# A change to a kernel

A Trainium2 kernel in raw Bass. Each change is traced through the code before it is run; then its result is given, and at the end why.

## The inputs

From the reference program:

~~~python
kernel_name = 'mk_adj_ffn_d1_adj_r2_59a5ae'
_drawn_inputs = setup_inputs
def setup_inputs(seed: int=0):
    np.random.seed(seed)
    _w = jnp.asarray
    def _rec_inputs():
        import jax
        import jax.numpy as jnp
        _gk = jax.random.key(seed)
        x = 7.22e-05 + 1 * jax.random.normal(jax.random.fold_in(_gk, 1), (32, 256, 256), jnp.float32)
        _a = jax.random.bernoulli(jax.random.fold_in(_gk, 2), 0.0625, (256, 256))
        _af = _a.astype(jnp.float32)
        adj = _af
        return (x, adj)
    x, adj = _rec_inputs()
    def _L0_gnn_setup():
        import jax, jax.numpy as jnp
        import numpy as np
        B, N, D = (8, 1024, 256)
        key = jax.random.key(seed)
        k1, k2, k3, k4, k5 = jax.random.split(key, 5)
        neuron_states = jax.random.normal(k1, (B, N, D), dtype=jnp.float32)
        adjacency = jax.random.randint(k2, (N, N), 0, 2).astype(jnp.float32)
        scale = 1.0 / np.sqrt(D)
        Wq = jax.random.normal(k3, (D, D), dtype=jnp.float32) * scale
        Wk = jax.random.normal(k4, (D, D), dtype=jnp.float32) * scale
        Wv = jax.random.normal(k5, (D, D), dtype=jnp.float32) * scale
        return {'neuron_states': neuron_states, 'adjacency': adjacency, 'Wq': Wq, 'Wk': Wk, 'Wv': Wv}
    _L0_gnn_all = _L0_gnn_setup()
    _L0_gnn_in = {k: v for k, v in _L0_gnn_all.items() if k in ('Wq', 'Wk', 'Wv')}
    del _L0_gnn_all
    def _L0_ffn_setup():
        import jax, jax.numpy as jnp
        import numpy as np
        D_MODEL = 256
        NUM_EXPERTS = 8
        TOP_K = 2
        FFN_MULT = 2
        HIDDEN = FFN_MULT * D_MODEL
        BATCH, SEQ = (4, 1024)
        key = jax.random.key(seed)
        k_x, k_g, k_bg, k_w1, k_w3, k_w2 = jax.random.split(key, 6)
        sd = 1.0 / np.sqrt(D_MODEL).astype(np.float32)
        sh = 1.0 / np.sqrt(HIDDEN).astype(np.float32)
        return {'x': jax.random.normal(k_x, (BATCH, SEQ, D_MODEL), dtype=jnp.float32), 'Wg': jax.random.normal(k_g, (D_MODEL, NUM_EXPERTS), dtype=jnp.float32) * sd, 'bg': jax.random.normal(k_bg, (NUM_EXPERTS,), dtype=jnp.float32) * 0.01, 'W1': jax.random.normal(k_w1, (NUM_EXPERTS, D_MODEL, HIDDEN), dtype=jnp.float32) * sd, 'W3': jax.random.normal(k_w3, (NUM_EXPERTS, D_MODEL, HIDDEN), dtype=jnp.float32) * sd, 'W2': jax.random.normal(k_w2, (NUM_EXPERTS, HIDDEN, D_MODEL), dtype=jnp.float32) * sh}
    _L0_ffn_all = _L0_ffn_setup()
    _L0_ffn_in = {k: v for k, v in _L0_ffn_all.items() if k in ('Wg', 'bg', 'W1', 'W3', 'W2')}
    del _L0_ffn_all
    return {'x': x, 'adj': adj, 'L0_gnn_Wq': _L0_gnn_in['Wq'], 'L0_gnn_Wk': _L0_gnn_in['Wk'], 'L0_gnn_Wv': _L0_gnn_in['Wv'], 'L0_ffn_Wg': _L0_ffn_in['Wg'], 'L0_ffn_bg': _L0_ffn_in['bg'], 'L0_ffn_W1': _L0_ffn_in['W1'], 'L0_ffn_W3': _L0_ffn_in['W3'], 'L0_ffn_W2': _L0_ffn_in['W2']}
def setup_inputs(seed=0):
    import zlib
    import numpy as np
    out = dict(_drawn_inputs(seed))
    spreads = {}
    factors = {'L0_ffn_bg': 2.983}
    for name, (base, spread) in spreads.items():
        noise = np.random.default_rng([zlib.crc32(name.encode()), seed]).standard_normal(out[name].shape)
        drawn = base * np.exp(spread * noise) if base else spread * noise
        out[name] = jnp.asarray(drawn.astype(out[name].dtype))
    for name, factor in factors.items():
        out[name] = (out[name] * factor).astype(out[name].dtype)
    return out
~~~

## The kernel

This version passes the check below. Parts that the changes do not touch are left out, as marked.

~~~python
from contextlib import ExitStack
import concourse.bass as bass
from concourse import mybir
ALU = mybir.AluOpType
ACT = mybir.ActivationFunctionType
F32 = mybir.dt.float32
F32R = mybir.dt.float32r
BF16 = mybir.dt.bfloat16
I32 = mybir.dt.int32
U32 = mybir.dt.uint32
AX_X = mybir.AxisListType.X
P = 128
EPS = 1e-5
TOP_K = 2
UNROLL = 4
class Index:
    def __init__(self, base, i=None, unroll=1):
        self.base, self.i, self.unroll = base, i, unroll
    def __add__(self, n):
        return Index(self.base + n, self.i, self.unroll)
    def __sub__(self, n):
        return self + (-n)
    def value(self, scale=1, plus=0):
        if self.i is None:
            return scale * self.base + plus
        return self.i * (scale * self.unroll) + (scale * self.base + plus)
    def before(self, ring=1):
        if self.i is None:
            return self.base // ring
        return self.i * (self.unroll // ring) + self.base // ring
    def place(self, ring):
        return self.base % ring
    def within(self, n):
        return self.i is not None or 0 <= self.base < n
def steps(eng, first, last, rolled_first, rolled_last, unroll, body):
    for k in range(first, rolled_first):
        body(Index(k))
    count = (rolled_last - rolled_first + 1) // unroll
    with eng.Fori(0, count) as i:
        for u in range(unroll):
            body(Index(rolled_first + u, i, unroll))
    for k in range(rolled_first + count * unroll, last + 1):
        body(Index(k))
def wait(eng, sem, count):
    if isinstance(count, int):
        if count <= 0:
            return
    else:
        assert count.min_val > 0
    eng.wait_ge(sem, count)
def hold(eng, held):
    eng.sem_inc(held, 1)
def graph_and_experts(nc, x, adj, w_q, w_k, w_v, w_gate, b_gate, w_1, w_3, w_2, out):
    BATCHES, NODES, D = x.shape
    EXPERTS, _, HID = w_1.shape
    TOKENS = BATCHES * NODES
    NT = NODES // P
    DC = D // P
    HC = HID // P
    TILES = TOKENS // P
    SLOTS = (TOP_K * TOKENS + EXPERTS * (P - 1)) // P
    ROWS = EXPERTS * TILES + (SLOTS - TOP_K * TILES)
    SPARE = ROWS * P
    TABLE = SPARE + P
    assert DC == NT == 2 and HID <= 512 and SLOTS > P and TABLE % P == 0
    S2 = SLOTS - P
    WEIGHTS = DC * HID
    assert WEIGHTS == HC * D
    ctx = ExitStack()
    with ctx:
        def sem(name):
            return ctx.enter_context(nc.semaphore(name))
        def sems(name, n):
            return [sem(f"{name}{i}") for i in range(n)]
        bank = [ctx.enter_context(nc.psum_tensor(f"bank{i}", [P, 512], F32)) for i in range(8)]
        tables = [nc.dram_tensor(f"table{j}", (TABLE, 2), F32, kind="Internal").ap() for j in range(TOP_K * NT)]
        tokens_dram = nc.dram_tensor("tokens", (TOKENS + P, D), F32, kind="Internal").ap()
        ALIGN = 32
        first_byte = -(-nc.sbuf_base // ALIGN) * ALIGN
        class Area:
            def __init__(self, start, size):
                self.at, self.end = start, start + size
            def __call__(self, name, shape, dt=F32):
                n = mybir.dt.size(dt)
                for m in shape[1:]:
                    n *= m
                t = nc.alloc_sbuf_tensor_at(name, shape, dt, offset=self.at)
                self.at += -(-n // ALIGN) * ALIGN
                assert self.at <= self.end, (name, self.at - self.end)
                return t
        UP = EXPERTS * DC * HID * 4
        DOWN = EXPERTS * HC * D * 4
        LAST = DOWN // EXPERTS
        SLOT = (2 * D + 2 * DC * P + HID + 2 * HC * P + 2 * D) * 4
        up_area = Area(first_byte, 4 * UP)
        down_at = up_area.end
        slot_at = down_at + 2 * DOWN
        keep = Area(slot_at + SLOT, nc.sbuf_usable_end - slot_at - SLOT)
        def weights(name, area, n):
            hi = area(f"{name}_hi", [P, n], F32R)
            at = area.at
            lo = area(f"{name}_lo", [P, n], F32R)
            raw = Area(at, n * 4)(f"{name}_raw", [P, n])
            return hi, lo, raw
        up_hi, up_lo, up_raw = weights("up", up_area, 2 * UP // 4)
        w2_hi, w2_lo, w2_raw = weights("w2", Area(down_at, 2 * DOWN), DOWN // 4)
        area = Area(slot_at, SLOT)
        xg = area("xg", [P, 2, D])
        xgt_hi = area("xgt_hi", [P, DC, P], F32R)
        xgt_lo = area("xgt_lo", [P, DC, P], F32R)
        h = area("h", [P, HID])
        ht_hi = area("ht_hi", [P, HC, P], F32R)
        late_at = area.at
        ht_lo = area("ht_lo", [P, HC, P], F32R)
        y = area("y", [P, 2, D])
        area = Area(slot_at, late_at - slot_at)
        by_slot1 = area("by_slot1", [P, TOP_K * NT, P, 2])
        id_sum1 = area("id_sum1", [P, P])
        is_pad1 = area("is_pad1", [P, P])
        expert_f = area("expert_f", [1, SLOTS])
        slot_free = area("slot_free", [1, SLOTS])
        by_slot2 = Area(late_at, slot_at + SLOT - late_at)("by_slot2", [S2, TOP_K * NT, P, 2])
        area = Area(slot_at, late_at - slot_at)
        zero_rows = area("zero_rows", [P, D])
        blank = area("blank", [P, TABLE // P, 2])
        ER = 4
        ident = keep("ident", [P, P])
        ids = keep("ids", [P, SLOTS], U32)
        gates = keep("gates", [P, SLOTS])
        weights_at = keep("weights_at", [1, SLOTS], I32)
        gather_id = keep("gather_id", [P, 2], U32)
        scatter_id = keep("scatter_id", [P, 2], U32)
        first_free = keep("first_free", [P, EXPERTS])
        start_row = keep("start_row", [P, EXPERTS])
        entry = keep("entry", [P, ER, TOP_K, NT, 2])
        row_u = keep("row_u", [P, ER, TOP_K * NT], U32)
        id_sum2 = keep("id_sum2", [P, S2])
        is_pad2 = keep("is_pad2", [P, S2])
        pad_id = keep("pad_id", [P, 1])
        slot_no = keep("slot_no", [P, 2])
        all_ones = keep("all_ones", [P, EXPERTS])
        count_i = keep("count_i", [P, EXPERTS], I32)
        slots_i = keep("slots_i", [P, EXPERTS], I32)
        slots_of = keep("slots_of", [P, EXPERTS])
        slots_end = keep("slots_end", [P, EXPERTS])
        slot_gap = keep("slot_gap", [P, EXPERTS])
        past = keep("past", [P, 2, EXPERTS])
        skipped = keep("skipped", [P, 2, EXPERTS])
        table_row = keep("table_row", [P, 2])
        table_row_u = keep("table_row_u", [P, 2], U32)
        XR = 4
        small = Area(down_at, DOWN - LAST)
        x_in = small("x_in", [P, XR, NT, D])
        x1 = small("x1", [P, 2, NT, D])
        v = small("v", [P, NT, D])
        rel = small("rel", [P, NT, NODES])
        rel_sq = small("rel_sq", [P, NT, NODES])
        sq_sum = small("sq_sum", [P, NODES])
        adj_sb = small("adj_sb", [P, NT, NODES])
        wq_sb = small("wq_sb", [P, DC, D])
        wk_sb = small("wk_sb", [P, DC, D])
        wv_sb = small("wv_sb", [P, DC, D])
        area = Area(down_at + DOWN, DOWN - LAST)
        xn = area("xn", [P, 2, NT, D])
        xnt_hi = area("xnt_hi", [P, 2, DC, NODES], F32R)
        xnt_lo = area("xnt_lo", [P, 2, DC, NODES], F32R)
        g_hi = area("g_hi", [P, DC, NODES], F32R)
        g_lo = area("g_lo", [P, DC, NODES], F32R)
        at_hi = area("at_hi", [P, DC, D], F32R)
        at_lo = area("at_lo", [P, DC, D], F32R)
        wvt_hi = area("wvt_hi", [P, DC, D], F32R)
        wvt_lo = area("wvt_lo", [P, DC, D], F32R)
        half = small("half", [P, NT])
        part1 = small("part1", [P, NT, 6])
        mean1 = small("mean1", [P, 2, NT, 2])
        var1 = small("var1", [P, 2, NT])
        rstd1 = small("rstd1", [P, 2, NT])
        shift1 = small("shift1", [P, 2, NT])
        norm_sq = small("norm_sq", [P, NT])
        norm_inv = small("norm_inv", [P, NT])
        part2 = small("part2", [P, NT, 6])
        mean2 = small("mean2", [P, NT, 2])
        var2 = small("var2", [P, NT])
        rstd2 = small("rstd2", [P, NT])
        shift2 = small("shift2", [P, NT])
        ones_col = small("ones_col", [P, 1])
        area = Area(down_at + DOWN - LAST, LAST)
        xn2 = area("xn2", [P, 2, NT, D])
        area = Area(down_at + 2 * DOWN - LAST, LAST)
        xn2_t = area("xn2_t", [P, DC, NODES])
        wg_sb = area("wg_sb", [P, DC, EXPERTS])
        bg_sb = area("bg_sb", [P, EXPERTS])
        before = area("before", [P, P], BF16)
        ones = area("ones", [P, P], BF16)
        token_no = area("token_no", [P, TILES])
        expert_no = area("expert_no", [P, EXPERTS])
        spare_row = area("spare_row", [P, 1])
        logit = area("logit", [P, NT, EXPERTS])
        top = area("top", [P, NT, 8])
        top_at = area("top_at", [P, NT, 8], U32)
        top_no = area("top_no", [P, TOP_K, NT])
        chosen = area("chosen", [P, TOP_K, NT, EXPERTS])
        either = area("either", [P, NT, EXPERTS], BF16)
        margin = area("margin", [P, NT])
        rank = area("rank", [P, NT, EXPERTS])
        picked = area("picked", [P, TOP_K * NT, EXPERTS])
        row = area("row", [P, TOP_K * NT])
        held_dve = sem("held_dve")
        held_pool = sem("held_pool")
        x_loaded = sems("x_loaded", XR)
        graph_w_loaded = sem("graph_w_loaded")
        gate_w_loaded = sem("gate_w_loaded")
        up_loaded = sem("up_loaded")
        up_rest_loaded = sem("up_rest_loaded")
        down_loaded = sems("down_loaded", EXPERTS)
        up_hi_ready = sem("up_hi_ready")
        up_lo_ready = sem("up_lo_ready")
        down_hi_ready = sem("down_hi_ready")
        down_lo_ready = sem("down_lo_ready")
        adj_loaded = sem("adj_loaded")
        ident_zero = sem("ident_zero")
        ident_made = sem("ident_made")
        before_made = sem("before_made")
        iotas_made = sem("iotas_made")
        zeros_made = sem("zeros_made")
        consts_made = sem("consts_made")
        blank_made = sem("blank_made")
        blank_stored = sem("blank_stored")
        spare_stored = sem("spare_stored")
        a_done = sem("a_done")
        wvt_done = sem("wvt_done")
        a_hi_ready = sem("a_hi_ready")
# ... lines 233 to 284 left out
        entries_stored = sems("entries_stored", TOP_K * NT)
        plan = sem("plan")
        tablerow_ready = sem("tablerow_ready")
        experts_ready = sem("experts_ready")
# ... lines 289 to 316 left out
        RE = NT * EXPERTS
        logit_ps = bank[7][:, 0:RE].rearrange("p (t e) -> p t e", t=NT)
        rank_ps = bank[6][:, 64:64 + RE].rearrange("p (t e) -> p t e", t=NT)
        count_ps = bank[6][:, 64 + RE:64 + RE + EXPERTS]
        byslot1_ps = [bank[5 + c][:, 128:128 + P] for c in range(2)]
        byslot2_ps = [bank[6 + c][:, 256:256 + S2] for c in range(2)]
        up1_ps, up3_ps = bank[0], bank[1]
        ht_ps = bank[2][:, :].rearrange("p (c n) -> p c n", c=HC)
# ... lines 325 to 329 left out
        def batch_rows(rows, b):
            return rows[bass.ds(b.value(NT), NT), :, :].rearrange("t p d -> p t d")
        LAG = 6
        G_ROLL = (LAG + 3, LAG + 2 + (BATCHES - LAG - 4) // UNROLL * UNROLL)
        PIECE = 2 * EXPERTS * WEIGHTS // BATCHES
        assert PIECE * BATCHES == 2 * EXPERTS * WEIGHTS
        UP_FIRST, UP_SOON = 2 * EXPERTS - 6, 2
        assert UP_SOON < UP_FIRST and UP_SOON * WEIGHTS // PIECE - 1 + 5 < G_ROLL[0]
        def up_piece(u, t):
            return t[:, bass.ds(u.value(PIECE), PIECE)]
        def down_piece(e, *of):
            return [t[:, e * HC * D:(e + 1) * HC * D] for t in of]
        down_loads = {BATCHES + 2: range(0, 2), BATCHES + 3: range(2, 5), BATCHES + 4: range(5, EXPERTS - 1)}
        down_splits = {BATCHES + 3: range(0, 2)}
        def graph_steps(eng, body):
            steps(eng, 0, BATCHES - 1 + LAG, *G_ROLL, UNROLL, body)
        E_ROLL = (3, 3 + (SLOTS - 4) // UNROLL * UNROLL - 1)
        def expert_steps(eng, body):
            steps(eng, 0, SLOTS, *E_ROLL, UNROLL, body)
        block = ctx.enter_context(nc.Block())
        @block.sync
        def _(sp):
            def load_x(b):
                sp.dma_start(x_in[:, b.place(XR)], batch_rows(x_rows, b)).then_inc(x_loaded[b.place(XR)], 16)
            load_x(Index(0))
            for w, to in ((w_q, wq_sb), (w_k, wk_sb), (w_v, wv_sb)):
                sp.dma_start(to[:, :, :], w.rearrange("(c p) d -> p c d", p=P)).then_inc(graph_w_loaded, 16)
            sp.dma_start(adj_sb[:, :, :], adj.rearrange("(t p) n -> p t n", p=P)).then_inc(adj_loaded, 16)
            for b in range(1, XR):
                load_x(Index(b))
            sp.dma_start(wg_sb[:, :, :], w_gate.rearrange("(c p) e -> p c e", p=P)).then_inc(gate_w_loaded, 16)
            sp.dma_start(bg_sb[:, :], b_gate.partition_broadcast(P)).then_inc(gate_w_loaded, 16)
            sp.wait_ge(zeros_made, 1)
            sp.dma_start(token_rows[TILES], zero_rows[:, :]).then_inc(spare_stored, 16)
            sp.dma_start(out_rows[TILES], zero_rows[:, :]).then_inc(spare_stored, 16)
            sp.wait_ge(blank_made, 1)
            for table in tables:
                sp.dma_start(table.rearrange("(p j) c -> p j c", p=P), blank[:, :, :]).then_inc(blank_stored, 16)
            def load_up(n, loaded):
                sp.dma_start(up_raw[:, n * WEIGHTS:(n + 1) * WEIGHTS].rearrange("p (c n) -> p c n", c=DC),
                             (w_1, w_3)[n // EXPERTS][n % EXPERTS].rearrange("(c p) n -> p c n", p=P)) \
                    .then_inc(loaded, 16)
            up_rest = {3: range(UP_FIRST, UP_FIRST + 3), 4: range(UP_FIRST + 3, 2 * EXPERTS)}
            for n in range(UP_FIRST):
                load_up(n, up_loaded)
            def load_down(e):
                if e >= 2:
                    sp.wait_ge(down_loaded[e - 2], 16)
                (to,) = down_piece(e, w2_raw)
                sp.dma_start(to.rearrange("p (c n) -> p c n", c=HC),
                             w_2[e].rearrange("(c p) n -> p c n", p=P)).then_inc(down_loaded[e], 16)
            def step(k):
                b = k - 3
                if b.within(BATCHES):
                    wait(sp, x1_ready, b.value(NT, NT))
                    sp.dma_start(batch_rows(out_rows, b), x1[:, b.place(2)]).then_inc(x1_stored[b.place(2)], 16)
                nxt = k + 1
                if nxt.within(BATCHES) and (nxt.i is not None or nxt.base >= XR):
                    load_x(nxt)
                if k.i is None:
                    for n in up_rest.get(k.base, []):
                        load_up(n, up_rest_loaded)
                    for e in down_loads.get(k.base, []):
                        if e == 0:
                            sp.wait_ge(rel_done, BATCHES)
                        load_down(e)
                if b.within(BATCHES):
                    wait(sp, xn2_ready, b.value(NT, NT))
                    sp.dma_start(batch_rows(token_rows, b), xn2[:, b.place(2)]).then_inc(xn2_stored[b.place(2)], 16)
            graph_steps(sp, step)
            sp.wait_ge(rowu_ready, BATCHES)
            sp.wait_ge(id_ready, BATCHES * TOP_K)
            sp.wait_ge(gate_ready, BATCHES * TOP_K)
            load_down(EXPERTS - 1)
        @block.gpsimd
        def _(pool):
# ... lines 406 to 410 left out
            pool.affine_select(out=before[:, :], in_=before[:, :], compare_op=ALU.is_gt, fill=0.0, base=0,
                               pattern=[[1, P]], channel_multiplier=-1).then_inc(before_made, 1)
            pool.memset(zero_rows[:, :], 0.0).then_inc(zeros_made, 1)
            pool.memset(half[:, :], -0.5).then_inc(iotas_made, 1)
            pool.iota(expert_no[:, :], [[1, EXPERTS]], base=0, channel_multiplier=0,
# ... lines 416 to 422 left out
            pool.iota(slot_no[:, :], [[P, 2]], base=0, channel_multiplier=1,
                      allow_small_or_imprecise_dtypes=True).then_inc(iotas_made, 1)
            pool.iota(slot_free[:, :], [[1, SLOTS]], base=0, channel_multiplier=0,
                      allow_small_or_imprecise_dtypes=True).then_inc(iotas_made, 1)
            pool.iota(pad_id[:, :], [[0, 1]], base=TOKENS + 1, channel_multiplier=1,
                      allow_small_or_imprecise_dtypes=True).then_inc(iotas_made, 1)
            def store_entries(c, kk):
                q = c.place(ER)
                for t in range(NT):
                    j = kk * NT + t
                    wait(pool, entries_stored[j], c.value(16))
                    hold(pool, held_pool)
                    pool.indirect_dma_start(
                        tables[j][:, :], bass.IndirectOffsetOnAxis(row_u[:, q, j:j + 1], 0),
                        entry[:, q, kk, t, :], None).then_inc(entries_stored[j], 16)
# ... lines 438 to 471 left out
            graph_steps(pool, step)
            def gather_entries(n, at, to, loaded):
                for j, table in enumerate(tables):
                    pool.wait_ge(entries_stored[j], 16 * BATCHES)
                    pool.indirect_dma_start(to[:, j].rearrange("s p c -> s (p c)"), None,
                                            table.rearrange("(r p) c -> r (p c)", p=P),
                                            bass.IndirectOffsetOnAxis(at, 0)).then_inc(loaded[j], 16)
            pool.wait_ge(tablerow_ready, 1)
            pool.wait_ge(blank_stored, 16 * len(tables))
# ... lines 481 to 486 left out
            def gather(s):
                q = s.place(2)
                wait(pool, xgt_done, (s - 1).value())
                pool.tensor_copy(gather_id[:, q:q + 1], ids[:, bass.ds(s.value(), 1)]).then_inc(gid_ready, 1)
                wait(pool, gid_ready, s.value(1, 1))
                hold(pool, held_pool)
                pool.indirect_dma_start(xg[:, q, :], None, tokens_dram[:, :],
                                        bass.IndirectOffsetOnAxis(gather_id[:, q:q + 1], 0)) \
                    .then_inc(xg_loaded[q], 16)
            def add(s):
                q = s.place(2)
                wait(pool, y_added, (s - 1).value(16))
                pool.tensor_copy(scatter_id[:, q:q + 1], ids[:, bass.ds(s.value(), 1)]).then_inc(sid_ready, 1)
                wait(pool, sid_ready, s.value(1, 1))
                wait(pool, y_added, s.value(16))
                wait(pool, y_ready, s.value(1, 1))
                hold(pool, held_pool)
                pool.indirect_dma_start(out[:, :], bass.IndirectOffsetOnAxis(scatter_id[:, q:q + 1], 0),
                                        y[:, q, :], None, compute_op=ALU.add).then_inc(y_added, 16)
            gather(Index(0))
            gather(Index(1))
            gather_entries(S2, table_row_u[0:S2, 1:2], by_slot2, byslot2_loaded)
            def expert_step(s):
                if s.i is None and s.base == 1:
                    pool.wait_ge(ids_ready, 2)
                if (s + 2).within(SLOTS):
                    gather(s + 2)
                if (s - 1).within(SLOTS):
                    add(s - 1)
            steps(pool, 0, SLOTS, 3, 3 + (SLOTS - 4) // 2 * 2 - 1, 2, expert_step)
            pool.wait_ge(y_added, 16 * SLOTS)
        @block.scalar
        def _(act):
            def split_down(e):
                hi, raw = down_piece(e, w2_hi, w2_raw)
                act.wait_ge(down_loaded[e], 16)
                if e == 0:
                    for q in range(2):
                        act.wait_ge(x1_stored[q], BATCHES // 2 * 16)
                if e == EXPERTS - 1:
                    for q in range(2):
                        act.wait_ge(xn2_stored[q], BATCHES // 2 * 16)
                    act.wait_ge(xn2t_done, BATCHES)
                act.copy(hi, raw).then_inc(down_hi_ready, 1)
# ... lines 531 to 594 left out
            act.wait_ge(byslot_done, 1)
            act.copy(gates[:, 0:P], byslot1_ps[1]).then_inc(gates_ready, 1)
            def transposed(s):
                wait(act, xgt_done, s.value(1, 1))
                act.copy(xgt_hi[:, :, :], xgt_ps).then_inc(xgthi_ready, 1)
            transposed(Index(0))
            def expert_step(s):
                d = s - 1
                if d.within(SLOTS):
                    wait(act, ht_done, d.value(1, 1))
                    wait(act, down_done, d.value())
                    act.copy(ht_hi[:, :, :], ht_ps).then_inc(hthi_ready, 1)
                if s.within(SLOTS):
                    wait(act, up1_done, s.value(1, 1))
                    wait(act, ht_done, s.value())
                    act.activation(h[:, :], up1_ps[:, :], ACT.Silu).then_inc(silu_ready, 1)
                if (s + 1).within(SLOTS):
                    transposed(s + 1)
                if d.within(SLOTS):
                    wait(act, down_done, d.value(1, 1))
                    wait(act, y_added, (d - 1).value(16))
                    act.activation(y[:, d.place(2), :], down_ps, ACT.Copy,
                                   scale=gates[:, bass.ds(d.value(), 1)]).then_inc(y_ready, 1)
                if s.i is None and s.base == 0:
                    act.wait_ge(byslot_done, 2)
                    act.copy(gates[:, P:SLOTS], byslot2_ps[1]).then_inc(gates_ready, 1)
                    act.wait_ge(gates_ready, 2)
            expert_steps(act, expert_step)
        @block.vector
        def _(dve):
            dve.memset(ones[:, :], 1.0).then_inc(consts_made, 1)
            dve.memset(ones_col[:, :], 1.0).then_inc(consts_made, 1)
            dve.memset(all_ones[:, :], 1.0).then_inc(consts_made, 1)
            dve.memset(blank[:, :, :], 0.0).then_inc(blank_made, 1)
            dve.wait_ge(iotas_made, 8)
            dve.tensor_copy(first_free[:, :], start_row[:, :]).then_inc(free_ready, 1)
            def lo_of_down(e):
                hi, lo, raw = down_piece(e, w2_hi, w2_lo, w2_raw)
                dve.wait_ge(down_hi_ready, e + 1)
                dve.tensor_tensor(lo, raw, hi, ALU.subtract).then_inc(down_lo_ready, 1)
            def step(k):
# ... lines 636 to 641 left out
                if r.within(BATCHES):
# ... lines 643 to 645 left out
                    dve.tensor_tensor(logit[:, :, :], logit_ps,
                                      bg_sb[:, :].unsqueeze(1).to_broadcast([P, NT, EXPERTS]),
                                      ALU.add).then_inc(logit_ready, 1)
                if k.within(BATCHES):
                    wait(dve, x_loaded[k.place(XR)], k.before(XR) * 16 + 16)
# ... lines 651 to 677 left out
                if k.within(BATCHES):
                    wait(dve, mean1_ready, k.value(NT, NT))
                    dve.tensor_scalar(var1[:, kq, :], mean1[:, kq, :, 1], EPS, None, ALU.add).then_inc(var1_ready, 1)
                if r.within(BATCHES):
                    wait(dve, topno_ready, r.value(1, 1))
                    for kk in range(TOP_K):
                        dve.tensor_tensor(chosen[:, kk], expert_no[:, :].unsqueeze(1).to_broadcast([P, NT, EXPERTS]),
                                          top_no[:, kk, :].unsqueeze(2).to_broadcast([P, NT, EXPERTS]),
                                          ALU.is_equal).then_inc(chosen_ready, 1)
                def residual(t):
                    if t == 0:
                        wait(dve, norminv_ready, b.value(1, 1))
                        wait(dve, mix_done, b.value(1, 1))
                        wait(dve, x1_stored[bq], b.before(2) * 16)
                        wait(dve, xn2_ready, (b - 1).value(NT))
                    dve.scalar_tensor_tensor(x1[:, bq, t, :], mix_ps[:, t, :], norm_inv[:, t:t + 1],
                                             x_in[:, b.place(XR), t, :], ALU.mult, ALU.add) \
                        .then_inc(x1_ready, 1)
                if b.within(BATCHES):
                    residual(0)
                if r.within(BATCHES):
                    wait(dve, chosen_ready, r.value(TOP_K, TOP_K))
                    wait(dve, prefix_done, r.value())
                    dve.tensor_tensor(either[:, :, :], chosen[:, 0], chosen[:, 1], ALU.add).then_inc(either_ready, 1)
                if m.within(BATCHES):
                    wait(dve, ghi_ready, m.value(1, 1))
# ... lines 704 to 706 left out
                if k.within(BATCHES):
                    wait(dve, rstd1_ready, k.value(1, 1))
                    dve.scalar_tensor_tensor(shift1[:, kq, :], mean1[:, kq, :, 0], -1.0, rstd1[:, kq, :],
                                             ALU.mult, ALU.mult).then_inc(shift1_ready, 1)
                if k.i is None and k.base == 1:
                    dve.wait_ge(a_hi_ready, 1)
# ... lines 713 to 718 left out
                        dve.bn_stats(part2[:, t, :], x1[:, bq, t, :]).then_inc(part2_ready, 1)
                if r.within(BATCHES):
                    wait(dve, prefix_done, r.value(1, 1))
                    wait(dve, free_ready, r.value(1, 1))
                    dve.tensor_tensor(rank[:, :, :], rank_ps,
                                      first_free[:, :].unsqueeze(1).to_broadcast([P, NT, EXPERTS]),
                                      ALU.add).then_inc(rank_ready, 1)
                if b.within(BATCHES):
                    wait(dve, part2_ready, b.value(NT, NT))
                    wait(dve, shift2_ready, b.value())
                    hold(dve, held_dve)
                    for t in range(NT):
                        dve.bn_aggr(mean2[:, t, :], part2[:, t, :]).then_inc(mean2_ready, 1)
                if b.within(BATCHES):
                    wait(dve, mean2_ready, b.value(NT, NT))
                    wait(dve, rstd2_ready, b.value())
                    dve.tensor_scalar(var2[:, :], mean2[:, :, 1], EPS, None, ALU.add).then_inc(var2_ready, 1)
                if m.within(BATCHES):
                    if m.i is None and m.base == 0:
                        dve.wait_ge(adj_loaded, 16)
                    wait(dve, rel_done, m.value(1, 1))
                    wait(dve, mix_done, m.value())
                    wait(dve, relsq_ready, m.value())
                    dve.tensor_tensor(rel[:, :, :], rel_ps, adj_sb[:, :, :], ALU.mult).then_inc(rel_ready, 1)
                if r.within(BATCHES):
                    wait(dve, rank_ready, r.value(1, 1))
                    dve.tensor_tensor(first_free[:, :], count_ps, first_free[:, :], ALU.add).then_inc(free_ready, 1)
                    for kk in range(TOP_K):
                        dve.tensor_tensor(picked[:, kk * NT:(kk + 1) * NT, :], chosen[:, kk], rank[:, :, :],
                                          ALU.mult).then_inc(picked_ready, 1)
                if b.within(BATCHES):
                    wait(dve, rstd2_ready, b.value(1, 1))
                    wait(dve, xn2_ready, b.value(NT))
                    dve.scalar_tensor_tensor(shift2[:, :], mean2[:, :, 0], -1.0, rstd2[:, :],
                                             ALU.mult, ALU.mult).then_inc(shift2_ready, 1)
                if t_.within(BATCHES):
                    wait(dve, xnthi_ready, t_.value(1, 1))
                    dve.tensor_tensor(xnt_lo[:, q], xnt_ps, xnt_hi[:, q], ALU.subtract).then_inc(xntlo_ready, 1)
                if r.within(BATCHES):
                    wait(dve, picked_ready, r.value(TOP_K, TOP_K))
                    dve.tensor_reduce(row[:, :], picked[:, :, :], AX_X, ALU.add).then_inc(row_ready, 1)
                    wait(dve, row_ready, r.value(1, 1))
                    wait(dve, id_ready, r.value(TOP_K, TOP_K))
                    dve.tensor_scalar(row_u[:, r.place(ER), :], row[:, :], spare_row[:, 0:1], None,
                                      ALU.add).then_inc(rowu_ready, 1)
                if m.within(BATCHES):
                    wait(dve, relsq_ready, m.value(1, 1))
                    wait(dve, norm_done, m.value())
                    dve.tensor_tensor(sq_sum[:, :], rel_sq[:, 0, :], rel_sq[:, 1, :], ALU.add) \
                        .then_inc(sqsum_ready, 1)
                if r.within(BATCHES):
                    wait(dve, up_hi_ready, r.value(1, 1))
                    dve.tensor_tensor(up_piece(r, up_lo), up_piece(r, up_raw), up_piece(r, up_hi), ALU.subtract) \
                        .then_inc(up_lo_ready, 1)
                if k.i is None:
                    for e in down_splits.get(k.base, []):
                        lo_of_down(e)
            graph_steps(dve, step)
            n = 0
            dve.wait_ge(free_ready, BATCHES + 1)
            dve.tensor_tensor(count_i[:, :], first_free[:, :], start_row[:, :], ALU.subtract).then_inc(plan, 1)
            dve.wait_ge(plan, n + 1)
            dve.tensor_scalar(count_i[:, :], count_i[:, :], P - 1, None, ALU.add).then_inc(plan, 1)
            dve.wait_ge(plan, n + 2)
            dve.tensor_scalar(slots_i[:, :], count_i[:, :], P.bit_length() - 1, None,
                              ALU.logical_shift_right).then_inc(plan, 1)
            dve.wait_ge(plan, n + 3)
            dve.tensor_copy(slots_of[:, :], slots_i[:, :]).then_inc(plan, 1)
            dve.wait_ge(plan, n + 4)
            dve.tensor_tensor_scan(slots_end[:, :], all_ones[:, :], slots_of[:, :], 0.0, ALU.mult, ALU.add) \
                .then_inc(plan, 1)
            dve.tensor_scalar(slot_gap[:, :], slots_of[:, :], -1.0, float(TILES), ALU.mult, ALU.add).then_inc(plan, 1)
            dve.wait_ge(plan, n + 6)
            for j in range(2):
                dve.tensor_scalar(past[:, j, :], slots_end[:, :], slot_no[:, j:j + 1], None, ALU.is_le) \
                    .then_inc(plan, 1)
            dve.wait_ge(plan, n + 8)
            dve.tensor_tensor(skipped[:, :, :], past[:, :, :],
                              slot_gap[:, :].unsqueeze(1).to_broadcast([P, 2, EXPERTS]), ALU.mult).then_inc(plan, 1)
            dve.wait_ge(plan, n + 9)
            dve.tensor_reduce(table_row[:, :], skipped[:, :, :], AX_X, ALU.add).then_inc(plan, 1)
            dve.wait_ge(plan, n + 10)
            dve.tensor_tensor(table_row_u[:, :], table_row[:, :], slot_no[:, :], ALU.add).then_inc(tablerow_ready, 1)
            dve.tensor_scalar(expert_f[:, :], slot_free[:, :], slots_end[0:1, 0:1], None, ALU.is_ge) \
                .then_inc(plan, 1)
            for e in range(1, EXPERTS):
                dve.wait_ge(plan, n + 10 + e)
                dve.scalar_tensor_tensor(expert_f[:, :], slot_free[:, :], slots_end[0:1, e:e + 1], expert_f[:, :],
                                         ALU.is_ge, ALU.add).then_inc(plan, 1)
            n += 10 + EXPERTS
            dve.wait_ge(plan, n)
            dve.tensor_scalar(weights_at[:, :], expert_f[:, :], float(EXPERTS - 1), float(WEIGHTS), ALU.min, ALU.mult) \
                .then_inc(experts_ready, 1)
            for e in range(2, EXPERTS):
                lo_of_down(e)
            def name_tokens(c, ps, id_sum, is_pad, at):
                dve.wait_ge(byslot_done, c + 1)
                dve.tensor_copy(id_sum[:, :], ps[0]).then_inc(plan, 1)
                dve.wait_ge(plan, n + 2 * c + 1)
                dve.tensor_scalar(is_pad[:, :], id_sum[:, :], 0.0, pad_id[:, 0:1], ALU.is_equal, ALU.mult) \
                    .then_inc(plan, 1)
                dve.wait_ge(plan, n + 2 * c + 2)
                dve.scalar_tensor_tensor(ids[:, at], id_sum[:, :], -1.0, is_pad[:, :], ALU.add, ALU.add) \
                    .then_inc(ids_ready, 1)
            name_tokens(0, byslot1_ps, id_sum1, is_pad1, slice(0, P))
            dve.wait_ge(ids_ready, 1)
            def transposed(s):
                wait(dve, xgthi_ready, s.value(1, 1))
                dve.tensor_tensor(xgt_lo[:, :, :], xgt_ps, xgt_hi[:, :, :], ALU.subtract).then_inc(xgtlo_ready, 1)
            transposed(Index(0))
            def expert_step(s):
                d = s - 1
                if d.within(SLOTS):
                    wait(dve, hthi_ready, d.value(1, 1))
                    dve.tensor_tensor(ht_lo[:, :, :], ht_ps, ht_hi[:, :, :], ALU.subtract).then_inc(htlo_ready, 1)
                if s.within(SLOTS):
                    wait(dve, up3_done, s.value(1, 1))
                    wait(dve, silu_ready, s.value(1, 1))
                    dve.tensor_tensor(h[:, :], up3_ps[:, :], h[:, :], ALU.mult).then_inc(h_ready, 1)
                if (s + 1).within(SLOTS):
                    transposed(s + 1)
                if s.i is None and s.base == 0:
                    dve.wait_ge(gates_ready, 2)
                    name_tokens(1, byslot2_ps, id_sum2, is_pad2, slice(P, SLOTS))
            expert_steps(dve, expert_step)
        @block.tensor
        def _(pe):
            def product(out_ps, left, right, first, last):
                for i, (a, b) in enumerate(((0, 0), (0, 1), (1, 0))):
                    mm = pe.matmul(out_ps, left[a], right[b], start=(first and i == 0), stop=(last and i == 2))
                return mm
            pe.wait_ge(ident_made, 1)
            pe.wait_ge(graph_w_loaded, 48)
            for c in range(DC):
                for e in range(DC):
                    mm = pe.matmul(g_ps[:, c, :], wq_sb[:, e, c * P:(c + 1) * P], wk_sb[:, e, :],
                                   start=(e == 0), stop=(e == DC - 1))
            mm.then_inc(a_done, 1)
            for c in range(DC):
                for e in range(DC):
                    mm = pe.transpose(v_ps[:, c, e * P:(e + 1) * P], wv_sb[:, e, c * P:(c + 1) * P], ident[:, :])
            mm.then_inc(wvt_done, 1)
            def step(k):
                m = k - 2
                if m.within(BATCHES):
                    q = m.place(2)
                    if m.i is None and m.base == 0:
                        pe.wait_ge(a_hi_ready, 1)
                        pe.wait_ge(a_lo_ready, 1)
                        pe.wait_ge(wvt_hi_ready, 1)
                        pe.wait_ge(wvt_lo_ready, 1)
                    wait(pe, xntlo_ready, m.value(1, 1))
                    wait(pe, glo_ready, m.value())
                    for c in range(DC):
                        cols = slice(c * P, (c + 1) * P)
                        for e in range(DC):
                            mm = product(g_ps[:, c, :], (at_hi[:, e, cols], at_lo[:, e, cols]),
                                         (xnt_hi[:, q, e, :], xnt_lo[:, q, e, :]), e == 0, e == DC - 1)
                    mm.then_inc(g_done, 1)
                    wait(pe, v_ready, m.value())
                    for t in range(NT):
                        for e in range(DC):
                            cols = slice(t * P, (t + 1) * P)
                            mm = product(v_ps[:, t, :], (xnt_hi[:, q, e, cols], xnt_lo[:, q, e, cols]),
                                         (wvt_hi[:, e, :], wvt_lo[:, e, :]), e == 0, e == DC - 1)
                    mm.then_inc(v_done, 1)
                b = k - 4
                if b.within(BATCHES):
                    wait(pe, xn2_ready, b.value(NT, NT))
                    wait(pe, xn2t_ready, b.value())
                    for t in range(NT):
                        for c in range(DC):
                            mm = pe.transpose(xn2t_ps[:, c, t * P:(t + 1) * P],
                                              xn2[:, b.place(2), t, c * P:(c + 1) * P], ident[:, :])
                    mm.then_inc(xn2t_done, 1)
                r = k - 5
                if r.within(BATCHES):
                    if r.i is None and r.base == 0:
                        pe.wait_ge(before_made, 1)
                        pe.wait_ge(consts_made, 2)
                    wait(pe, either_ready, r.value(1, 1))
                    pe.matmul(rank_ps[:, 0, :], before[:, :], either[:, 0, :], start=True, stop=True)
                    pe.matmul(rank_ps[:, 1, :], before[:, :], either[:, 1, :], start=True, stop=False)
                    pe.matmul(rank_ps[:, 1, :], ones[:, :], either[:, 0, :], start=False, stop=True)
                    pe.matmul(count_ps, ones[:, :], either[:, 0, :], start=True, stop=False)
                    pe.matmul(count_ps, ones[:, :], either[:, 1, :], start=False, stop=True).then_inc(prefix_done, 1)
                if m.within(BATCHES):
                    wait(pe, glo_ready, m.value(1, 1))
                    wait(pe, rel_ready, m.value())
                    for t in range(NT):
                        for e in range(DC):
                            cols = slice(t * P, (t + 1) * P)
                            mm = product(rel_ps[:, t, :], (xnt_hi[:, q, e, cols], xnt_lo[:, q, e, cols]),
                                         (g_hi[:, e, :], g_lo[:, e, :]), e == 0, e == DC - 1)
                    mm.then_inc(rel_done, 1)
                f = k - 1
                if f.within(BATCHES):
                    wait(pe, xn_ready, f.value(NT, NT))
                    wait(pe, xntlo_ready, f.value())
                    for t in range(NT):
                        for c in range(DC):
                            mm = pe.transpose(xnt_ps[:, c, t * P:(t + 1) * P],
                                              xn[:, f.place(2), t, c * P:(c + 1) * P], ident[:, :])
                    mm.then_inc(xnt_done, 1)
                if b.within(BATCHES):
                    if b.i is None and b.base == 0:
                        pe.wait_ge(gate_w_loaded, 32)
                    wait(pe, xn2t_ready, b.value(1, 1))
                    wait(pe, logit_ready, b.value())
                    for t in range(NT):
                        for e in range(DC):
                            mm = pe.matmul(logit_ps[:, t, :], xn2_t[:, e, t * P:(t + 1) * P], wg_sb[:, e, :],
                                           start=(e == 0), stop=(e == DC - 1))
                    mm.then_inc(logit_done, 1)
                if m.within(BATCHES):
                    wait(pe, rel_ready, m.value(1, 1))
                    wait(pe, v_ready, m.value(1, 1))
                    wait(pe, x1_ready, m.value(NT))
                    for t in range(NT):
# ... lines 938 to 949 left out
            graph_steps(pe, step)
            def by_row(n, of, loaded, ps):
                for j in range(len(tables)):
                    pe.wait_ge(loaded[j], 16)
                    for c in range(2):
                        mm = pe.matmul(ps[c], of[:, j, :, c], ident[0:n, 0:n],
                                       start=(j == 0), stop=(j == len(tables) - 1))
                mm.then_inc(byslot_done, 1)
            pe.wait_ge(xn2t_ready, BATCHES)
            pe.wait_ge(normsq_ready, BATCHES)
            pe.wait_ge(free_ready, BATCHES + 1)
            by_row(P, by_slot1, byslot1_loaded, byslot1_ps)
            pe.wait_ge(experts_ready, 1)
            pe.wait_ge(up_lo_ready, BATCHES)
# ... lines 964 to 967 left out
            def read_next(s):
                pe.reg_load(next_at_w, weights_at[0:1, bass.ds(s.value(), 1)])
            def transpose_x(s):
                wait(pe, xg_loaded[s.place(2)], s.before(2) * 16 + 16)
                wait(pe, xgtlo_ready, s.value())
                for c in range(DC):
                    mm = pe.transpose(xgt_ps[:, c, :], xg[:, s.place(2), c * P:(c + 1) * P], ident[:, :])
                mm.then_inc(xgt_done, 1)
# ... lines 976 to 978 left out
            def expert_step(s):
                d = s - 1
                pe.reg_mov(down_at_w, up_at_w)
                pe.reg_mov(up_at_w, next_at_w)
                if d.within(SLOTS):
                    wait(pe, h_ready, d.value(1, 1))
                    wait(pe, htlo_ready, d.value())
                    for c in range(HC):
                        mm = pe.transpose(ht_ps[:, c, :], h[:, c * P:(c + 1) * P], ident[:, :])
                    mm.then_inc(ht_done, 1)
                if s.within(SLOTS):
                    w = pe.snap(up_at_w, min_val=0, max_val=(EXPERTS - 1) * DC * HID)
                    wait(pe, xgtlo_ready, s.value(1, 1))
# ... lines 992 to 1002 left out
                    mm.then_inc(up3_done, 1)
                if (s + 1).within(SLOTS):
                    transpose_x(s + 1)
                    read_next(s + 1)
                if s.i is None and s.base == 0:
                    pe.wait_ge(logit_ready, BATCHES)
                    pe.wait_ge(gates_ready, 1)
                    by_row(S2, by_slot2, byslot2_loaded, byslot2_ps)
                if d.within(SLOTS):
                    w = pe.snap(down_at_w, min_val=0, max_val=(EXPERTS - 1) * HC * D)
                    if d.i is None and d.base == 0:
# ... lines 1014 to 1022 left out
def kernel(x, adj, L0_gnn_Wq, L0_gnn_Wk, L0_gnn_Wv, L0_ffn_Wg, L0_ffn_bg, L0_ffn_W1, L0_ffn_W3, L0_ffn_W2):
# ... lines 1024 to 1030 left out
    for name, a in given.items():
        a = np.ascontiguousarray(a)
        arrays[f"in_{name}"] = a
        args.append(nc.dram_tensor(f"in_{name}", a.shape, mybir.dt.from_np(a.dtype), kind="ExternalInput").ap())
    batches, nodes, d = x.shape
    out = nc.dram_tensor("out", (batches * nodes + P, d), F32, kind="ExternalOutput").ap()
# ... lines 1037 to 1040 left out
~~~

## The check

Each version is built for the chip and then run in the instruction-level simulator with its race detector on. The run must end, and the outputs must be finite and agree with the reference within bounds. A version can fail by a data race, a semaphore race, a deadlock, NaN or inf, wrong values, a read of memory that it has not written, or a refusal by the build. The simulator fills memory that was never written with NaN and refuses most reads of bytes that still belong to an earlier tile.

## Change 1, to the kernel above

~~~diff
--- before.py
+++ after.py
@@ -115,12 +115,11 @@
         y = area("y", [P, 2, D])
         area = Area(slot_at, late_at - slot_at)
         by_slot1 = area("by_slot1", [P, TOP_K * NT, P, 2])
-        id_sum1 = area("id_sum1", [P, P])
         is_pad1 = area("is_pad1", [P, P])
         expert_f = area("expert_f", [1, SLOTS])
         slot_free = area("slot_free", [1, SLOTS])
         by_slot2 = Area(late_at, slot_at + SLOT - late_at)("by_slot2", [S2, TOP_K * NT, P, 2])
-        area = Area(slot_at, late_at - slot_at)
+        area = Area(slot_at, SLOT // 2)
         zero_rows = area("zero_rows", [P, D])
         blank = area("blank", [P, TABLE // P, 2])
         ER = 4
@@ -134,7 +133,6 @@
         start_row = keep("start_row", [P, EXPERTS])
         entry = keep("entry", [P, ER, TOP_K, NT, 2])
         row_u = keep("row_u", [P, ER, TOP_K * NT], U32)
-        id_sum2 = keep("id_sum2", [P, S2])
         is_pad2 = keep("is_pad2", [P, S2])
         pad_id = keep("pad_id", [P, 1])
         slot_no = keep("slot_no", [P, 2])
@@ -811,16 +809,14 @@
                 .then_inc(experts_ready, 1)
             for e in range(2, EXPERTS):
                 lo_of_down(e)
-            def name_tokens(c, ps, id_sum, is_pad, at):
+            def name_tokens(c, ps, is_pad, at):
                 dve.wait_ge(byslot_done, c + 1)
-                dve.tensor_copy(id_sum[:, :], ps[0]).then_inc(plan, 1)
-                dve.wait_ge(plan, n + 2 * c + 1)
-                dve.tensor_scalar(is_pad[:, :], id_sum[:, :], 0.0, pad_id[:, 0:1], ALU.is_equal, ALU.mult) \
+                dve.tensor_scalar(is_pad[:, :], ps[0], 0.0, pad_id[:, 0:1], ALU.is_equal, ALU.mult) \
                     .then_inc(plan, 1)
-                dve.wait_ge(plan, n + 2 * c + 2)
-                dve.scalar_tensor_tensor(ids[:, at], id_sum[:, :], -1.0, is_pad[:, :], ALU.add, ALU.add) \
+                dve.wait_ge(plan, n + c + 1)
+                dve.scalar_tensor_tensor(ids[:, at], ps[0], -1.0, is_pad[:, :], ALU.add, ALU.add) \
                     .then_inc(ids_ready, 1)
-            name_tokens(0, byslot1_ps, id_sum1, is_pad1, slice(0, P))
+            name_tokens(0, byslot1_ps, is_pad1, slice(0, P))
             dve.wait_ge(ids_ready, 1)
             def transposed(s):
                 wait(dve, xgthi_ready, s.value(1, 1))
@@ -839,7 +835,7 @@
                     transposed(s + 1)
                 if s.i is None and s.base == 0:
                     dve.wait_ge(gates_ready, 2)
-                    name_tokens(1, byslot2_ps, id_sum2, is_pad2, slice(P, SLOTS))
+                    name_tokens(1, byslot2_ps, is_pad2, slice(P, SLOTS))
             expert_steps(dve, expert_step)
         @block.tensor
         def _(pe):
~~~

### Trace

1. The diff, hunk by hunk.
   - Hunk 1 removes `id_sum1` from the area that begins at `slot_at`. `is_pad1`, `expert_f` and `slot_free` slide down, and the area for `zero_rows` and `blank` gets size `SLOT // 2`.
   - Hunk 2 removes `id_sum2` from `keep`, so later `keep` buffers slide down.
   - Hunk 3 drops the copy in `name_tokens`. Both remaining instructions read `ps[0]` in PSUM, and the `plan` waits change.
   - Hunks 3 and 4 change the two calls to match.

2. Constants. x is (32, 256, 256), so BATCHES = 32, NODES = 256 and D = 256; EXPERTS = 8 and HID = 512.
   - TOKENS = 8192, TILES = 64, SLOTS = (16384 + 1016) // 128 = 135, S2 = 7.
   - ROWS = 512 + 7 = 519, SPARE = 66432, TABLE = 66560, TABLE // P = 520.
   - SLOT = (512 + 512 + 512 + 1024 + 512) * 4 = 12288 bytes, so SLOT // 2 = 6144.
   - `late_at - slot_at` = 2048 + 1024 + 1024 + 2048 + 2048 = 8192.

3. Does the new area size trip the assertion `assert self.at <= self.end`? `zero_rows` takes 256 * 4 = 1024 bytes and `blank` takes 520 * 2 * 4 = 4160, together 5184. That is below 6144, so both still fit and both keep their addresses: `zero_rows` at [0, 1024) and `blank` at [1024, 5184) relative to `slot_at`. The size argument alone moves nothing.

4. Where do the slid buffers land? `by_slot1` is 4 * 128 * 2 * 4 = 4096 bytes, at [0, 4096).
   - Before the change: `id_sum1` [4096, 4608), `is_pad1` [4608, 5120), `expert_f` 540 bytes padded to 544 at [5120, 5664), `slot_free` from 5664.
   - After the change: `is_pad1` [4096, 4608), `expert_f` [4608, 5148) with the next start at 5152, `slot_free` [5152, 5692).
   - `blank` ends at 5184, so `slot_free` now shares bytes [5152, 5184) with it on partition 0, where the 135 values live. These are eight fp32 words. Formerly `slot_free` began 480 bytes past `blank`.

5. Are those accesses ordered? The start-up writers and readers are:
   - GpSimd: `pool.iota(slot_free[:, :], [[1, SLOTS]], ...)`, which increments `iotas_made`.
   - VectorE: `dve.memset(blank[:, :, :], 0.0).then_inc(blank_made, 1)`, the fourth instruction of its stream, with no wait in front of it.
   - Sync queue: after `sp.wait_ge(blank_made, 1)`, four DMAs read all of `blank`, incrementing `blank_stored`.
   
   VectorE's first wait is `dve.wait_ge(iotas_made, 8)`, placed after the memset, so it does not order the iota before the memset. Could GpSimd order the memset before the iota? The printed lines leading up to the iota contain no wait on `blank_made`. Part of that stretch, lines 406 to 410 and 416 to 422, is left out. Eight increments of `iotas_made` are awaited; `half`, `expert_no`, `slot_no`, `slot_free` and `pad_id` account for five, so three more increments, presumably the initial writes of `token_no`, `spare_row` and `start_row`, belong in the unseen stretch.

6. Would a hidden wait on `blank_made` close it? It would order only the memset. The `blank` DMAs read the same bytes later, and the printed GpSimd wait `pool.wait_ge(blank_stored, 16 * len(tables))` stands after `graph_steps`, far below the iota. A first wait for all 64 counts in front of the iota would be needed, and the old layout gave no reason for one since the buffers were disjoint. The Trainium skill's architecture page says each engine has its own instruction stream and runs in parallel, ordered only through semaphores. The pair memset and iota is thus a write against a write, and iota against the DMA reads is a write against a read. Nothing printed orders either.

7. Which values would result? If the memset lands last, `slot_free` for slots 0 to 7 is zero instead of 0..7 and the expert choice for these slots could be disturbed. If the iota lands first or mid-way, the tail of table rows loaded from partition 0 could be nonzero. Either effect depends on the schedule; the missing ordering does not.

8. Do the other slid buffers collide too? `expert_f` at [4608, 5148) and `is_pad1` at [4096, 4608) lie under `blank`, but they are written by VectorE only after the graph. `expert_f` comes after `free_ready` reached 33, which depends on batches whose table entries sit behind the plan. `is_pad1` is written after `byslot_done`, and the `by_slot1` gather stands behind `blank_stored`. `expert_f` previously overlapped `blank` too, at [5120, 5184), so this pair is not new in kind. It adds no stronger fault than step 5.

9. Are the new operands in `name_tokens` legal? `ps[0]` is fp32 in PSUM; `byslot1_ps[0]` is bank 5 columns 128 to 255 and `byslot2_ps[0]` is bank 6 columns 256 to 262. Each instruction has only one PSUM tensor input: `pad_id` is a pointer scalar in SBUF and `is_pad` is an SBUF tensor. The Trainium skill's PSUM page allows at most one PSUM tensor input on VectorE, so the operands hold.

10. Do the `plan` counts fit? After `n += 10 + EXPERTS`, n = 18. The printed increments are 1, 1, 1, 1, then 2 (scan and `slot_gap`), 2 for `past`, 1 and 1, giving 10, then 1 + 7 for `expert_f`, total 18. `name_tokens(0)` raises it to 19 and waits for n + 1 = 19; `name_tokens(1)` raises it to 20 and waits for n + 2 = 20. The counts agree.

11. Does ScalarE collide with the PSUM reads? It reads `byslot1_ps[1]` in bank 6 and `byslot2_ps[1]` in bank 7. VectorE reads banks 5 and 6 respectively, and `dve.wait_ge(gates_ready, 2)` puts the second `name_tokens` after both ScalarE copies. The first pair uses different banks. Later PE writes to bank 6 depend on assignments in the left-out lines 325 to 329, so nothing is claimed there.

12. Weighing. The token naming itself holds by operands and counts. The shrunk layout does not: 32 bytes on partition 0 belong both to `slot_free` and to `blank`, written at start-up by GpSimd and VectorE with no semaphore between them, and read by the blank DMAs. That is met at the very beginning, before any value could be compared, so the forecast is a data race.

Verdict before the run: it fails with a data race (chance of passing: 4 in 100).

### Result

The version failed with a data race.

~~~text
RaceCondition: Single-core race (core 0)
WRITE(slot_free_65) without proper synchronization with prior op WRITE(blank_68) which is DVE instruction #4, but this WRITE is only synchronized with DVE instructions through #0.
Prior Instruction I-1945 : DVE Memset out=[dt.float32@blank_68_set:[[1040, 128], [1, 1040]]] mode=Const constant=0  update:S[blank_made]++1
Current Instruction I-348 :  PL Iota out=[dt.float32@slot_free_65_set:[[135, 1], [1, 135]]] pattern=[[1, 135]] base=0 channel_multiplier=0  update:S[iotas_made]++1
~~~

## Trying a fix

Steps 4 and 5 found this: the iota of `slot_free_65` (135 words, I-348) meets DVE instruction #4, the memset of `blank_68` (1040 words, I-1945), synchronized only through #0. Removing `id_sum1` caused the overlap; the repair must put `slot_free` past `blank` and keep the copy removed.

~~~diff
--- before.py
+++ after.py
@@ -118,9 +118,9 @@
         is_pad1 = area("is_pad1", [P, P])
         expert_f = area("expert_f", [1, SLOTS])
-        slot_free = area("slot_free", [1, SLOTS])
         by_slot2 = Area(late_at, slot_at + SLOT - late_at)("by_slot2", [S2, TOP_K * NT, P, 2])
         area = Area(slot_at, SLOT // 2)
         zero_rows = area("zero_rows", [P, D])
         blank = area("blank", [P, TABLE // P, 2])
+        slot_free = area("slot_free", [1, SLOTS])
         ER = 4
         ident = keep("ident", [P, P])
~~~

`slot_free` now occupies [5184, 5728) relative to `slot_at`: after `blank`, past `expert_f` ending at 5152, and inside the 6144-byte area. Its iota shares no byte with the memset or the blank DMAs. `expert_f` and `is_pad1` overlapped `blank` before too. The remaining risk is the longer life of `ps[0]` in PSUM, where later bank assignments are left out; the `plan` counts hold, so passing is likely. Chance of passing: 88 in 100.

The patched version passed the check.

The run confirms that `slot_free` at [5184, 5728), past `blank`, ends the race, and that the `plan` counts and the direct PSUM reads pass; the patched version was not run on a chip. The patch cures the fault: the two start-up writes share no byte. It adds no wait and gives up no part of the change. Moving `slot_free` past `blank` is one repair and not the only one, so "must" in the try is too strong: a wait in front of the iota for all 64 counts of `blank_stored` would also order the pair. `expert_f` and `is_pad1` still lie under `blank`, and the check passes with them there. Later bank assignments are in lines left out, so for these the text has only the passing run.

## Why change 1 failed

The deciding rule, from the Trainium skill's architecture page, is that engines run in parallel and only semaphores order them. Before the change no semaphore ordered the two start-up writes either: a gap of 480 bytes past `blank` protected them. A chip would be exposed too: an iota landing between the memset and the blank DMAs puts nonzero words into the tables (not run).

The trace in hindsight. Step 5 decided it, on the 32-byte overlap that step 4 computed. Step 7 is false where it says "If the iota lands first or mid-way" the table rows could be nonzero: an iota that lands first is overwritten with zeros by the memset, and the nonzero tail needs an iota after the memset and before the DMA reads. Step 8's "table entries sit behind the plan" is also false: the plan's printed first wait is `dve.wait_ge(free_ready, BATCHES + 1)`, and no printed line makes `store_entries` wait on the plan. Steps 5, 6 and 11 leaned on left-out lines. The result settles the doubt of step 6: no hidden wait orders the iota after the memset.

To carry over. When a buffer is removed from a hand-packed area that a second area overlays, recompute the offset of each later buffer. For every new byte overlap, check that each pair of accesses of which at least one is a write is ordered, the reads of DMAs included.
